# A change to a kernel

A Trainium2 kernel in Tile for eight cores. Each change is traced through the code before it is run; then its result is given, and at the end why.

## The inputs

From the reference program:

~~~python
kernel_name = 'mk_prb_d1_jaxref_r4_c800f6'
_drawn_inputs = setup_float32
def setup_float32(seed: int=0):
    np.random.seed(seed)
    _w = jnp.asarray
    def _L0_attn_setup():
        import jax, jax.numpy as jnp
        import numpy as np
        B, S, D = (2, 512, 256)
        N_HEADS, N_KV_HEADS = (16, 4)
        HEAD_DIM = D // N_HEADS
        KV_GROUPS = N_HEADS // N_KV_HEADS
        ROPE_BASE = 10000.0
        def _apply_rope(t, cos, sin):
            t1, t2 = jnp.split(t, 2, axis=-1)
            return jnp.concatenate([t1 * cos - t2 * sin, t1 * sin + t2 * cos], axis=-1)
        key = jax.random.key(0)
        ks = jax.random.split(key, 5)
        s = 0.02
        return {'x': jax.random.normal(ks[0], (B, S, D), dtype=jnp.float32), 'wq': jax.random.normal(ks[1], (D, D), dtype=jnp.float32) * s, 'wk': jax.random.normal(ks[2], (D, N_KV_HEADS * HEAD_DIM), dtype=jnp.float32) * s, 'wv': jax.random.normal(ks[3], (D, N_KV_HEADS * HEAD_DIM), dtype=jnp.float32) * s, 'wo': jax.random.normal(ks[4], (D, D), dtype=jnp.float32) * s}
    _L0_attn_in = _L0_attn_setup()
    def _L0_ffn_setup():
        import jax, jax.numpy as jnp
        import numpy as np
        B, N, D = (4, 512, 256)
        SPARSITY = 0.01
        key = jax.random.key(0)
        k1, k2, k3 = jax.random.split(key, 3)
        x = jax.random.normal(k1, (B, N, D), dtype=jnp.float32)
        spatial = jax.random.normal(k2, (D, D), dtype=jnp.float32) * 0.02
        freq = jnp.fft.fft(spatial, axis=-1)
        k = int(D * SPARSITY)
        mag = jnp.abs(freq)
        kth = jax.lax.top_k(mag, k)[0][:, -1:]
        w_sparse = jnp.where(mag >= kth, freq, 0.0 + 0j)
        bias = jax.random.normal(k3, (D,), dtype=jnp.float32) * 0.01
        return {'x': x, 'w_freq_real': jnp.real(w_sparse).astype(jnp.float32), 'w_freq_imag': jnp.imag(w_sparse).astype(jnp.float32), 'bias': bias}
    _L0_ffn_in = _L0_ffn_setup()
    _d = {'L0_attn_x': _L0_attn_in['x'], 'L0_attn_wq': _L0_attn_in['wq'], 'L0_attn_wk': _L0_attn_in['wk'], 'L0_attn_wv': _L0_attn_in['wv'], 'L0_attn_wo': _L0_attn_in['wo'], 'L0_ffn_w_freq_real': _L0_ffn_in['w_freq_real'], 'L0_ffn_w_freq_imag': _L0_ffn_in['w_freq_imag'], 'L0_ffn_bias': _L0_ffn_in['bias']}
    _x0 = _d['L0_attn_x']
    _d['L0_attn_x'] = jax.random.normal(jax.random.fold_in(jax.random.key(0), 1), (2, 2048, 256), dtype=_x0.dtype)
    del _x0
    return _d
def setup_float32(seed=0):
    import zlib
    import numpy as np
    out = dict(_drawn_inputs(seed))
    spreads = {}
    factors = {'L0_attn_wq': 8.0,
     'L0_attn_wk': 8.0,
     'L0_attn_wv': 8.0,
     'L0_attn_wo': 8.0,
     'L0_ffn_bias': 27.383}
    for name, (base, spread) in spreads.items():
        noise = np.random.default_rng([zlib.crc32(name.encode()), seed]).standard_normal(out[name].shape)
        drawn = base * np.exp(spread * noise) if base else spread * noise
        out[name] = jnp.asarray(drawn.astype(out[name].dtype))
    for name, factor in factors.items():
        out[name] = (out[name] * factor).astype(out[name].dtype)
    return out
def setup_inputs():
    return {k: jnp.asarray(v).astype(jnp.bfloat16) for k, v in setup_float32(0).items()}
~~~

## The kernel

This version passes the check below.

~~~python
import numpy as np
import ml_dtypes
from concourse import bass, mybir
F32 = mybir.dt.float32
BF = mybir.dt.bfloat16
ACT = mybir.ActivationFunctionType
ALU = mybir.AluOpType
SHIFT = 12.0
def input_shard_spec():
    return {"L0_attn_x": ("core_a", None, None)}
def _tables():
    S = 2048
    d = np.arange(32)
    inv = 1.0 / 10000.0 ** (np.arange(8) / 8.0)
    pos = np.arange(S)
    cs = np.zeros((128, S))
    for kv in range(4):
        for dd in range(16):
            a = pos * inv[dd % 8]
            cs[kv * 32 + dd] = np.cos(a)
            cs[kv * 32 + 16 + dd] = np.sin(a) * (-1.0 if dd < 8 else 1.0)
    csq = np.stack([cs[:, j::4] for j in range(4)])
    n = np.arange(256)
    ang = 2 * np.pi * np.outer(n, n) / 256.0
    dft = np.stack([np.cos(ang), np.sin(ang), -np.sin(ang)])
    p = np.arange(128)
    i = np.arange(32)
    mask = np.stack([(4 * i[None, :] + j >= p[:, None]) for j in range(4)]).astype(np.float32)
    dup = ((p[:, None] // 32 == p[None, :] // 32) & (p[:, None] % 16 == p[None, :] % 16)).astype(np.float32)
    ident = np.eye(128)
    sel = np.zeros((128, 4))
    for kv in range(4):
        sel[kv * 32 + 16, kv] = 1.0
    b = lambda a: np.ascontiguousarray(a.astype(ml_dtypes.bfloat16))
    small = np.concatenate([dup, ident, sel], axis=1)
    return b(cs), b(csq), b(dft), b(mask), b(small)
def kernel(tc, ins, outs):
    nc = tc.nc
    out = outs[0]
    x = ins["L0_attn_x"]
    cs_np, csq_np, dft_np, mask_np, small_np = _tables()
    cs_d = nc.inline_tensor(cs_np, name="cs_tab")
    csq_d = nc.inline_tensor(csq_np, name="csq_tab")
    dft_d = nc.inline_tensor(dft_np, name="dft_tab")
    mask_d = nc.inline_tensor(mask_np, name="mask_tab")
    small_d = nc.inline_tensor(small_np, name="small_tab")
    pid = nc.partition_id()
    j = pid % 4
    NG = 3
    groups = [list(range(8))]
    with tc.sbuf_pool(name="const", bufs=1) as cp, tc.sbuf_pool(name="work", bufs=3) as wp, tc.sbuf_pool(
        name="pt", bufs=3
    ) as pp, tc.psum_pool(name="ps", bufs=2) as ps, tc.psum_pool(name="pacc", bufs=1) as pa, tc.psum_pool(
        name="pmisc", bufs=1
    ) as pm:
        xt = cp.tile([128, 16, 256], BF, name="xt")
        xv = x[0].rearrange("(t p) d -> p t d", p=128)
        small = cp.tile([128, 260], BF, name="small")
        wq = cp.tile([128, 2, 256], BF, name="wq")
        wk = cp.tile([128, 2, 64], BF, name="wk")
        wv = cp.tile([128, 2, 64], BF, name="wv")
        cs = cp.tile([128, 2048], BF, name="cs")
        csq = cp.tile([128, 512], BF, name="csq")
        mask = cp.tile([128, 32], BF, name="mask")
        xo = cp.tile([128, 4, 256], BF, name="xo")
        bias = cp.tile([128, 256], BF, name="bias")
        woe = cp.tile([128, 4, 256], BF, name="woe")
        dft = cp.tile([128, 3, 2, 256], BF, name="dft")
        wf = cp.tile([128, 2, 2, 256], BF, name="wf")
        nc.sync.dma_start(out=xt[:, 0:4, :], in_=xv[:, 0:4, :])
        nc.scalar.dma_start(out=small[:], in_=small_d[:, :])
        nc.scalar.dma_start(out=wk[:], in_=ins["L0_attn_wk"].rearrange("(k p) n -> p k n", p=128))
        nc.scalar.dma_start(out=wq[:], in_=ins["L0_attn_wq"].rearrange("(k p) n -> p k n", p=128))
        nc.sync.dma_start(out=cs[:, 0:512], in_=cs_d[:, 0:512])
        nc.scalar.dma_start(out=wv[:], in_=ins["L0_attn_wv"].rearrange("(k p) n -> p k n", p=128))
        nc.sync.dma_start(out=csq[:], in_=csq_d[bass.ds(j, 1), :, :].rearrange("a p n -> p (a n)"))
        nc.sync.dma_start(out=mask[:], in_=mask_d[bass.ds(j, 1), :, :].rearrange("a p n -> p (a n)"))
        for c in range(1, 4):
            nc.sync.dma_start(out=xt[:, 4 * c : 4 * c + 4, :], in_=xv[:, 4 * c : 4 * c + 4, :])
            nc.sync.dma_start(out=cs[:, 512 * c : 512 * c + 512], in_=cs_d[:, 512 * c : 512 * c + 512])
        nc.sync.dma_start(
            out=xo[:],
            in_=x[0].rearrange("(c i j) d -> i c j d", j=4, i=128)[:, :, bass.ds(j, 1), :].rearrange(
                "i c a d -> i c (a d)"
            ),
        )
        nc.gpsimd.memset(woe[:], 0.0)
        wov = ins["L0_attn_wo"].rearrange("(g k d) n -> k d g n", g=4, k=4)
        for kv in range(4):
            nc.sync.dma_start(out=woe[kv * 32 : kv * 32 + 16, :, :], in_=wov[kv])
        for a in range(3):
            nc.sync.dma_start(out=dft[:, a], in_=dft_d[a].rearrange("(k p) n -> p k n", p=128))
        nc.sync.dma_start(out=wf[:, 0], in_=ins["L0_ffn_w_freq_real"].rearrange("(k p) n -> p k n", p=128))
        nc.sync.dma_start(out=wf[:, 1], in_=ins["L0_ffn_w_freq_imag"].rearrange("(k p) n -> p k n", p=128))
        nc.sync.dma_start(out=bias[:], in_=ins["L0_ffn_bias"].rearrange("(a n) -> a n", a=1).broadcast_to([128, 256]))
        dup = small[:, 0:128]
        ident = small[:, 128:256]
        sel = small[:, 256:260]
        eps = cp.tile([128, 1], F32, name="eps")
        nsh = cp.tile([128, 1], F32, name="nsh")
        nc.gpsimd.memset(eps[:], 1e-5)
        nc.gpsimd.memset(nsh[:], -SHIFT)
        vaug = cp.tile([128, 16, 4, 32], BF, name="vaug")
        nc.gpsimd.memset(vaug[:], 1.0)
        wke = cp.tile([128, 2, 4, 32], BF, name="wke")
        wqe = cp.tile([128, 2, 16, 32], BF, name="wqe")
        for src, dst, n in ((wk, wke, 4), (wq, wqe, 16)):
            sv = src[:].rearrange("p k (h d) -> p k h d", d=16)
            nc.vector.tensor_copy(dst[:, :, :, 0:16], sv)
            nc.vector.tensor_copy(dst[:, :, :, 16:24], sv[:, :, :, 8:16])
            nc.vector.tensor_copy(dst[:, :, :, 24:32], sv[:, :, :, 0:8])
        xnT = cp.tile([128, 2, 2048], BF, name="xnT")
        xnTo = cp.tile([128, 2, 512], BF, name="xnTo")
        KT = cp.tile([128, 2048], BF, name="KT")
        QT = cp.tile([128, 4, 4, 128], BF, name="QT")
        M = cp.tile([128, 2, 256], BF, name="M")
        xb = cp.tile([128, 4, 256], F32, name="xb")
        def prologue(c):
            mv = wp.tile([128, 4, 2], F32, name="mv")
            for tt in range(4):
                st = wp.tile([128, 6], F32, name="st")
                nc.vector.bn_stats(st[:], xt[:, 4 * c + tt, :])
                nc.vector.bn_aggr(mv[:, tt, :], st[:])
            rstd = wp.tile([128, 4], F32, name="rstd")
            nc.scalar.activation(rstd[:], mv[:, :, 1], ACT.Ln, bias=eps[:])
            nc.scalar.activation(rstd[:], rstd[:], ACT.Exp, scale=-0.5)
            tp = pm.tile([128, 2, 512], BF, name="misc")
            for tt in range(4):
                xn = wp.tile([128, 256], BF, name="xn")
                nc.vector.tensor_scalar(
                    out=xn[:],
                    in0=xt[:, 4 * c + tt, :],
                    scalar1=mv[:, tt, 0:1],
                    scalar2=rstd[:, tt : tt + 1],
                    op0=ALU.subtract,
                    op1=ALU.mult,
                )
                for k in range(2):
                    nc.tensor.transpose(
                        tp[:, k, tt * 128 : tt * 128 + 128], xn[:, k * 128 : k * 128 + 128], ident
                    )
            cols = slice(512 * c, 512 * c + 512)
            ev = nc.scalar.copy if c == 0 else nc.vector.tensor_copy
            ev(xnT[:, :, cols], tp[:])
            nc.gpsimd.tensor_copy(
                xnTo[:, :, 128 * c : 128 * c + 128],
                xnT[:, :, cols].rearrange("p k (i j) -> p k i j", j=4)[:, :, :, bass.ds(j, 1)].rearrange(
                    "p k i a -> p k (i a)"
                ),
            )
            kp = pm.tile([128, 512], F32, name="misc")
            for k in range(2):
                nc.tensor.matmul(
                    kp[:], lhsT=wke[:, k].rearrange("p h d -> p (h d)"), rhs=xnT[:, k, cols], start=k == 0, stop=k == 1
                )
            ka = wp.tile([128, 512], BF, name="ka")
            nc.vector.tensor_tensor(out=ka[:], in0=kp[:], in1=cs[:, cols], op=ALU.mult)
            kd = pm.tile([128, 512], F32, name="misc")
            nc.tensor.matmul(kd[:], lhsT=dup, rhs=ka[:], start=True, stop=True)
            ev(KT[:, cols], kd[:])
            qp = pm.tile([128, 4, 128], F32, name="misc")
            for g in range(4):
                for k in range(2):
                    nc.tensor.matmul(
                        qp[:, g, :],
                        lhsT=wqe[:, k, 4 * g : 4 * g + 4, :].rearrange("p h d -> p (h d)"),
                        rhs=xnTo[:, k, 128 * c : 128 * c + 128],
                        start=k == 0,
                        stop=k == 1,
                    )
            nc.vector.tensor_tensor(
                out=QT[:, c],
                in0=qp[:],
                in1=csq[:, 128 * c : 128 * c + 128].unsqueeze(1).broadcast_to([128, 4, 128]),
                op=ALU.mult,
            )
            vp = pm.tile([128, 4, 64], F32, name="misc")
            for tt in range(4):
                for k in range(2):
                    nc.tensor.matmul(
                        vp[:, tt, :],
                        lhsT=xnT[:, k, 512 * c + 128 * tt : 512 * c + 128 * tt + 128],
                        rhs=wv[:, k, :],
                        start=k == 0,
                        stop=k == 1,
                    )
            nc.vector.tensor_copy(
                vaug[:, 4 * c : 4 * c + 4, :, 0:16], vp[:].rearrange("p t (h d) -> p t h d", d=16)
            )
        def ffn_weights():
            nc.gpsimd.tensor_tensor(
                out=xb[:], in0=xo[:], in1=bias[:].unsqueeze(1).broadcast_to([128, 4, 256]), op=ALU.add
            )
            UT = wp.tile([128, 2, 2, 256], BF, name="UT")
            for part in range(2):
                for oc in range(2):
                    up = pm.tile([128, 256], F32, name="misc")
                    n = 0
                    for w_i, d_i in ((0, 0), (1, 1)) if part == 0 else ((1, 0), (0, 2)):
                        for k in range(2):
                            nc.tensor.matmul(
                                up[:],
                                lhsT=wf[:, w_i, k, oc * 128 : oc * 128 + 128],
                                rhs=dft[:, d_i, k, :],
                                start=n == 0,
                                stop=n == 3,
                            )
                            n += 1
                    nc.vector.tensor_copy(UT[:, part, oc, :], up[:])
            for nk in range(2):
                mp = pm.tile([128, 256], F32, name="misc")
                n = 0
                for part, d_i in ((0, 0), (1, 2)):
                    for oc in range(2):
                        nc.tensor.matmul(
                            mp[:],
                            lhsT=UT[:, part, oc, nk * 128 : nk * 128 + 128],
                            rhs=dft[:, d_i, oc, :],
                            start=n == 0,
                            stop=n == 3,
                        )
                        n += 1
                nc.vector.tensor_scalar(out=M[:, nk, :], in0=mp[:], scalar1=1.0 / 256, scalar2=None, op0=ALU.mult)
        def banks_of(c):
            full = []
            for t in range(4 * c + 1):
                for kv in range(4):
                    full.append([(t, kv, 0, 0)])
            for kv in range(4):
                full.append([(4 * c + 1, kv, 32, 0), (4 * c + 3, kv, 96, 384)])
            half = [[(4 * c + 2, kv, 64, 0)] for kv in range(4)]
            gs = [full[i : i + NG] for i in range(0, len(full), NG)]
            gs += [half[0:2], half[2:4]]
            return gs
        def attention(c):
            acc = pa.tile([128, 4, 128], F32, name="acc")
            last_t = 4 * c + 2
            for gi, g in enumerate(banks_of(c)):
                nb = len(g)
                w = 256 if len(g[0]) == 1 and g[0][0][2] == 64 else 512
                s = ps.tile([128, NG, 512], F32, name="S")
                for bi, segs in enumerate(g):
                    for t, kv, off, so in segs:
                        wg = 128 - off
                        nc.tensor.matmul(
                            s[:, bi, so : so + 4 * wg],
                            lhsT=KT[kv * 32 : kv * 32 + 32, t * 128 : t * 128 + 128],
                            rhs=QT[kv * 32 : kv * 32 + 32, c, :, off:128],
                            start=True,
                            stop=True,
                        )
                pt = pp.tile([128, NG, 512], BF, name="P")
                nc.scalar.activation(pt[:, 0:nb, 0:w], s[:, 0:nb, 0:w], ACT.Exp, bias=nsh[:], scale=0.25)
                for bi, segs in enumerate(g):
                    for t, kv, off, so in segs:
                        wg = 128 - off
                        if t >= 4 * c:
                            v = pt[:, bi, so : so + 4 * wg].rearrange("p (g w) -> p g w", g=4)[:, :, 0:32]
                            nc.vector.tensor_tensor(
                                out=v, in0=v, in1=mask[:].unsqueeze(1).broadcast_to([128, 4, 32]), op=ALU.mult
                            )
                for bi, segs in enumerate(g):
                    for t, kv, off, so in segs:
                        wg = 128 - off
                        nc.tensor.matmul(
                            acc[kv * 32 : kv * 32 + 32, :, off:128],
                            lhsT=vaug[:, t, kv, :],
                            rhs=pt[:, bi, so : so + 4 * wg].rearrange("p (g w) -> p g w", g=4),
                            start=t == 0,
                            stop=t == last_t,
                            skip_group_check=True,
                        )
            return acc
        def finish(c, acc):
            o = wp.tile([128, 4, 128], BF, name="o")
            nc.vector.tensor_copy(o[:], acc[:])
            lp = pm.tile([128, 4, 4], F32, name="misc")
            for g in range(4):
                nc.tensor.matmul(lp[:, g, :], lhsT=o[:, g, :], rhs=sel, start=True, stop=True)
            r32 = wp.tile([128, 4, 4], F32, name="r32")
            nc.vector.reciprocal(r32[:], lp[:])
            rb = wp.tile([128, 4, 4, 32], BF, name="rb")
            nc.vector.tensor_copy(rb[:], r32[:].unsqueeze(3).broadcast_to([128, 4, 4, 32]))
            bp = pm.tile([128, 4, 128], F32, name="misc")
            for g in range(4):
                nc.tensor.matmul(
                    bp[:, g, :],
                    lhsT=rb[:, g].rearrange("p k d -> p (k d)"),
                    rhs=ident,
                    start=True,
                    stop=True,
                )
            on = wp.tile([128, 4, 128], BF, name="on")
            nc.vector.tensor_tensor(out=on[:], in0=o[:], in1=bp[:], op=ALU.mult)
            op = pm.tile([128, 256], F32, name="misc")
            for k in range(2):
                nc.tensor.matmul(
                    op[:], lhsT=xnTo[:, k, 128 * c : 128 * c + 128], rhs=M[:, k, :], start=k == 0, stop=False
                )
            for g in range(4):
                nc.tensor.matmul(op[:], lhsT=on[:, g, :], rhs=woe[:, g, :], start=False, stop=g == 3)
            res = wp.tile([128, 256], BF, name="res", bufs=4)
            nc.vector.tensor_tensor(out=res[:], in0=op[:], in1=xb[:, c, :], op=ALU.add)
            every = cp.tile([128, 8, 256], BF, name=f"every{c}")
            with tc.collective(replica_groups=groups, shared_outs=[every[:]], sems=1) as cc:
                (recv,) = cc.sems
                inc = cc.remote_dma_broadcast_einops(every[:], res[:], remote_sem=recv, repeat="R p f -> S p R f")
                cc.wait_inc(recv, inc, acquire=[every[:]])
            for b in range(2):
                nc.sync.dma_start(
                    out=out[b, 512 * c : 512 * c + 512, :].rearrange("(i j) d -> i j d", j=4),
                    in_=every[:, 4 * b : 4 * b + 4, :],
                )
        prologue(0)
        for c in range(4):
            acc = attention(c)
            if c == 0:
                ffn_weights()
            if c < 3:
                prologue(c + 1)
            finish(c, acc)
~~~

## The check

Each version is built for the chip and then run in the instruction-level simulator with its race detector on. The run must end, and the outputs must be finite and agree with the reference within bounds. A version can fail by a data race, a semaphore race, a deadlock, NaN or inf, wrong values, a read of memory that it has not written, or a refusal by the build. The simulator fills memory that was never written with NaN and refuses most reads of bytes that still belong to an earlier tile. Tile gives a tile its slot at its first write; tiles of one tag take their slots in the order in which the code first writes them, while other ready work may be reordered; a deadlock over slots is found when the kernel is built. The race detector takes semaphore waits and drains, with what follows from them, as order. Queue order serves between TensorE's matmuls and transposes, except in the row-tile case below; on another engine it does not order a compute instruction's write after an earlier compute instruction's read, whatever the distance. It also counts as data races, when nothing orders them, two engines on one PSUM bank and 32-partition quadrant, reads included; two matmuls from different row tiles of one tiling mode into one bank and quadrant; and two Pool instructions in which different Q7 cores both read or both write the same 16 partitions, the cores being counted from each operand's start partition. A wait on an engine's compute instruction covers its earlier compute instructions. Most reads of SBUF or PSUM bytes last written under another tensor's name are refused, padding included.

## Change 1, to the kernel above

~~~diff
--- before.py
+++ after.py
@@ -3,6 +3,7 @@
 from concourse import bass, mybir
 F32 = mybir.dt.float32
 BF = mybir.dt.bfloat16
+HF = mybir.dt.float16
 ACT = mybir.ActivationFunctionType
 ALU = mybir.AluOpType
 SHIFT = 12.0
@@ -32,18 +33,21 @@
     for kv in range(4):
         sel[kv * 32 + 16, kv] = 1.0
     b = lambda a: np.ascontiguousarray(a.astype(ml_dtypes.bfloat16))
-    small = np.concatenate([dup, ident, sel], axis=1)
-    return b(cs), b(csq), b(dft), b(mask), b(small)
+    h = lambda a: np.ascontiguousarray(a.astype(np.float16))
+    small = np.concatenate([dup, ident], axis=1)
+    smallb = np.concatenate([ident, sel, mask[0] * 0], axis=1)
+    return h(cs), h(csq), b(dft), b(mask), h(small), b(smallb)
 def kernel(tc, ins, outs):
     nc = tc.nc
     out = outs[0]
     x = ins["L0_attn_x"]
-    cs_np, csq_np, dft_np, mask_np, small_np = _tables()
+    cs_np, csq_np, dft_np, mask_np, small_np, smallb_np = _tables()
     cs_d = nc.inline_tensor(cs_np, name="cs_tab")
     csq_d = nc.inline_tensor(csq_np, name="csq_tab")
     dft_d = nc.inline_tensor(dft_np, name="dft_tab")
     mask_d = nc.inline_tensor(mask_np, name="mask_tab")
     small_d = nc.inline_tensor(small_np, name="small_tab")
+    smallb_d = nc.inline_tensor(smallb_np, name="smallb_tab")
     pid = nc.partition_id()
     j = pid % 4
     NG = 3
@@ -53,174 +57,247 @@
     ) as pp, tc.psum_pool(name="ps", bufs=2) as ps, tc.psum_pool(name="pacc", bufs=1) as pa, tc.psum_pool(
         name="pmisc", bufs=1
     ) as pm:
+        vaug = cp.tile([128, 16, 4, 32], BF, name="vaug")
+        nc.vector.memset(vaug[:], 1.0)
+        woe = cp.tile([128, 4, 256], BF, name="woe")
+        eps = cp.tile([128, 1], F32, name="eps")
+        nsh = cp.tile([128, 1], F32, name="nsh")
+        mhalf = cp.tile([128, 4], F32, name="mhalf")
+        warm = cp.tile([128, 1], F32, name="warm")
+        nc.gpsimd.memset(eps[:], 1e-5)
+        nc.gpsimd.memset(nsh[:], -SHIFT)
+        nc.gpsimd.memset(mhalf[:], -0.5)
+        nc.scalar.activation(warm[:], eps[:], ACT.Sqrt, bias=eps[:])
+        nc.gpsimd.memset(woe[:], 0.0)
         xt = cp.tile([128, 16, 256], BF, name="xt")
         xv = x[0].rearrange("(t p) d -> p t d", p=128)
-        small = cp.tile([128, 260], BF, name="small")
+        small = cp.tile([128, 256], HF, name="small")
+        smallb = cp.tile([128, 164], BF, name="smallb")
         wq = cp.tile([128, 2, 256], BF, name="wq")
         wk = cp.tile([128, 2, 64], BF, name="wk")
         wv = cp.tile([128, 2, 64], BF, name="wv")
-        cs = cp.tile([128, 2048], BF, name="cs")
-        csq = cp.tile([128, 512], BF, name="csq")
+        cs = cp.tile([128, 2048], HF, name="cs")
+        csq = cp.tile([128, 512], HF, name="csq")
         mask = cp.tile([128, 32], BF, name="mask")
         xo = cp.tile([128, 4, 256], BF, name="xo")
         bias = cp.tile([128, 256], BF, name="bias")
-        woe = cp.tile([128, 4, 256], BF, name="woe")
         dft = cp.tile([128, 3, 2, 256], BF, name="dft")
         wf = cp.tile([128, 2, 2, 256], BF, name="wf")
-        nc.sync.dma_start(out=xt[:, 0:4, :], in_=xv[:, 0:4, :])
-        nc.scalar.dma_start(out=small[:], in_=small_d[:, :])
-        nc.scalar.dma_start(out=wk[:], in_=ins["L0_attn_wk"].rearrange("(k p) n -> p k n", p=128))
-        nc.scalar.dma_start(out=wq[:], in_=ins["L0_attn_wq"].rearrange("(k p) n -> p k n", p=128))
+        nc.sync.dma_start(out=xt[:, 0:2, :], in_=xv[:, 0:2, :])
+        nc.sync.dma_start(out=xt[:, 2:4, :], in_=xv[:, 2:4, :])
+        nc.sync.dma_start(out=wk[:], in_=ins["L0_attn_wk"].rearrange("(k p) n -> p k n", p=128))
+        nc.sync.dma_start(out=small[:], in_=small_d[:, :])
+        nc.sync.dma_start(out=wq[:], in_=ins["L0_attn_wq"].rearrange("(k p) n -> p k n", p=128))
         nc.sync.dma_start(out=cs[:, 0:512], in_=cs_d[:, 0:512])
-        nc.scalar.dma_start(out=wv[:], in_=ins["L0_attn_wv"].rearrange("(k p) n -> p k n", p=128))
+        nc.sync.dma_start(out=wv[:], in_=ins["L0_attn_wv"].rearrange("(k p) n -> p k n", p=128))
         nc.sync.dma_start(out=csq[:], in_=csq_d[bass.ds(j, 1), :, :].rearrange("a p n -> p (a n)"))
-        nc.sync.dma_start(out=mask[:], in_=mask_d[bass.ds(j, 1), :, :].rearrange("a p n -> p (a n)"))
         for c in range(1, 4):
             nc.sync.dma_start(out=xt[:, 4 * c : 4 * c + 4, :], in_=xv[:, 4 * c : 4 * c + 4, :])
+            if c == 1:
+                nc.sync.dma_start(out=mask[:], in_=mask_d[bass.ds(j, 1), :, :].rearrange("a p n -> p (a n)"))
             nc.sync.dma_start(out=cs[:, 512 * c : 512 * c + 512], in_=cs_d[:, 512 * c : 512 * c + 512])
+        nc.sync.dma_start(out=smallb[:], in_=smallb_d[:, :])
+        for a in range(3):
+            nc.sync.dma_start(out=dft[:, a], in_=dft_d[a].rearrange("(k p) n -> p k n", p=128))
+        nc.sync.dma_start(out=wf[:, 0], in_=ins["L0_ffn_w_freq_real"].rearrange("(k p) n -> p k n", p=128))
+        nc.sync.dma_start(out=wf[:, 1], in_=ins["L0_ffn_w_freq_imag"].rearrange("(k p) n -> p k n", p=128))
         nc.sync.dma_start(
             out=xo[:],
             in_=x[0].rearrange("(c i j) d -> i c j d", j=4, i=128)[:, :, bass.ds(j, 1), :].rearrange(
                 "i c a d -> i c (a d)"
             ),
         )
-        nc.gpsimd.memset(woe[:], 0.0)
         wov = ins["L0_attn_wo"].rearrange("(g k d) n -> k d g n", g=4, k=4)
         for kv in range(4):
             nc.sync.dma_start(out=woe[kv * 32 : kv * 32 + 16, :, :], in_=wov[kv])
-        for a in range(3):
-            nc.sync.dma_start(out=dft[:, a], in_=dft_d[a].rearrange("(k p) n -> p k n", p=128))
-        nc.sync.dma_start(out=wf[:, 0], in_=ins["L0_ffn_w_freq_real"].rearrange("(k p) n -> p k n", p=128))
-        nc.sync.dma_start(out=wf[:, 1], in_=ins["L0_ffn_w_freq_imag"].rearrange("(k p) n -> p k n", p=128))
-        nc.sync.dma_start(out=bias[:], in_=ins["L0_ffn_bias"].rearrange("(a n) -> a n", a=1).broadcast_to([128, 256]))
+        nc.sync.dma_start(
+            out=bias[:], in_=ins["L0_ffn_bias"].rearrange("(a n) -> a n", a=1).broadcast_to([128, 256])
+        )
         dup = small[:, 0:128]
         ident = small[:, 128:256]
-        sel = small[:, 256:260]
-        eps = cp.tile([128, 1], F32, name="eps")
-        nsh = cp.tile([128, 1], F32, name="nsh")
-        nc.gpsimd.memset(eps[:], 1e-5)
-        nc.gpsimd.memset(nsh[:], -SHIFT)
-        vaug = cp.tile([128, 16, 4, 32], BF, name="vaug")
-        nc.gpsimd.memset(vaug[:], 1.0)
+        identb = smallb[:, 0:128]
+        sel = smallb[:, 128:132]
         wke = cp.tile([128, 2, 4, 32], BF, name="wke")
         wqe = cp.tile([128, 2, 16, 32], BF, name="wqe")
         for src, dst, n in ((wk, wke, 4), (wq, wqe, 16)):
             sv = src[:].rearrange("p k (h d) -> p k h d", d=16)
-            nc.vector.tensor_copy(dst[:, :, :, 0:16], sv)
-            nc.vector.tensor_copy(dst[:, :, :, 16:24], sv[:, :, :, 8:16])
-            nc.vector.tensor_copy(dst[:, :, :, 24:32], sv[:, :, :, 0:8])
-        xnT = cp.tile([128, 2, 2048], BF, name="xnT")
-        xnTo = cp.tile([128, 2, 512], BF, name="xnTo")
-        KT = cp.tile([128, 2048], BF, name="KT")
-        QT = cp.tile([128, 4, 4, 128], BF, name="QT")
+            nc.gpsimd.tensor_copy(dst[:, :, :, 0:16], sv)
+            nc.gpsimd.tensor_copy(dst[:, :, :, 16:24], sv[:, :, :, 8:16])
+            nc.gpsimd.tensor_copy(dst[:, :, :, 24:32], sv[:, :, :, 0:8])
+        xnT = cp.tile([128, 2, 2048], HF, name="xnT")
+        xnTo = cp.tile([128, 2, 512], HF, name="xnTo")
+        KT = cp.tile([128, 2048], HF, name="KT")
+        QT = cp.tile([128, 4, 4, 128], HF, name="QT")
         M = cp.tile([128, 2, 256], BF, name="M")
-        xb = cp.tile([128, 4, 256], F32, name="xb")
+        xb = cp.tile([128, 4, 256], BF, name="xb")
+        base = cp.tile([128, 4, 256], F32, name="base")
+        mv = cp.tile([128, 16, 2], F32, name="mv")
+        rstd = cp.tile([128, 16], F32, name="rstd")
+        nmr = cp.tile([128, 16], F32, name="nmr")
+        def stats(c):
+            def go():
+                for t in range(4 * c, 4 * c + 4):
+                    st = wp.tile([128, 6], F32, name="st")
+                    nc.vector.bn_stats(st[:], xt[:, t, :])
+                    nc.vector.bn_aggr(mv[:, t, :], st[:])
+                ts = slice(4 * c, 4 * c + 4)
+                if c == 0:
+                    sd = wp.tile([128, 4], F32, name="sd")
+                    nc.scalar.activation(sd[:], mv[:, ts, 1], ACT.Sqrt, bias=eps[:])
+                    nc.scalar.activation(warm[:], eps[:], ACT.Exp)
+                    nc.vector.reciprocal(rstd[:, ts], sd[:])
+                    nc.vector.scalar_tensor_tensor(
+                        out=nmr[:, ts], in0=mv[:, ts, 0], scalar=-1.0, in1=rstd[:, ts], op0=ALU.mult, op1=ALU.mult
+                    )
+                else:
+                    ve = wp.tile([128, 4], F32, name="ve")
+                    nc.gpsimd.tensor_scalar(
+                        out=ve[:], in0=mv[:, ts, 1], scalar1=1e-5, scalar2=None, op0=ALU.add
+                    )
+                    nc.gpsimd.tensor_tensor(out=rstd[:, ts], in0=ve[:], in1=mhalf[:], op=ALU.pow)
+                    nm = wp.tile([128, 4], F32, name="nm")
+                    nc.gpsimd.tensor_scalar(
+                        out=nm[:], in0=mv[:, ts, 0], scalar1=-1.0, scalar2=None, op0=ALU.mult
+                    )
+                    nc.gpsimd.tensor_tensor(out=nmr[:, ts], in0=nm[:], in1=rstd[:, ts], op=ALU.mult)
+            return go
         def prologue(c):
-            mv = wp.tile([128, 4, 2], F32, name="mv")
-            for tt in range(4):
-                st = wp.tile([128, 6], F32, name="st")
-                nc.vector.bn_stats(st[:], xt[:, 4 * c + tt, :])
-                nc.vector.bn_aggr(mv[:, tt, :], st[:])
-            rstd = wp.tile([128, 4], F32, name="rstd")
-            nc.scalar.activation(rstd[:], mv[:, :, 1], ACT.Ln, bias=eps[:])
-            nc.scalar.activation(rstd[:], rstd[:], ACT.Exp, scale=-0.5)
-            tp = pm.tile([128, 2, 512], BF, name="misc")
-            for tt in range(4):
-                xn = wp.tile([128, 256], BF, name="xn")
-                nc.vector.tensor_scalar(
-                    out=xn[:],
-                    in0=xt[:, 4 * c + tt, :],
-                    scalar1=mv[:, tt, 0:1],
-                    scalar2=rstd[:, tt : tt + 1],
-                    op0=ALU.subtract,
-                    op1=ALU.mult,
+            st = {}
+            cols = slice(512 * c, 512 * c + 512)
+            def p_tile():
+                if c == 0:
+                    return ps.tile([128, NG, 512], F32, name="S")
+                return None
+            def norm():
+                tp = pm.tile([128, 2, 512], HF, name="misc")
+                for tt in range(4):
+                    t = 4 * c + tt
+                    xn = wp.tile([128, 256], HF, name="xn", bufs=4)
+                    if c == 0 and tt >= 2:
+                        nc.scalar.activation(
+                            xn[:], xt[:, t, :], ACT.Identity, bias=nmr[:, t : t + 1], scale=rstd[:, t : t + 1]
+                        )
+                    else:
+                        (nc.vector if c == 0 else nc.gpsimd).tensor_scalar(
+                            out=xn[:],
+                            in0=xt[:, t, :],
+                            scalar1=rstd[:, t : t + 1],
+                            scalar2=nmr[:, t : t + 1],
+                            op0=ALU.mult,
+                            op1=ALU.add,
+                        )
+                    for k in range(2):
+                        nc.tensor.transpose(tp[:, k, tt * 128 : tt * 128 + 128], xn[:, k * 128 : k * 128 + 128], ident)
+                if c == 0:
+                    nc.scalar.copy(xnT[:, 0, cols], tp[:, 0])
+                    nc.vector.tensor_copy(xnT[:, 1, cols], tp[:, 1])
+                else:
+                    nc.vector.tensor_copy(xnT[:, :, cols], tp[:])
+                nc.gpsimd.tensor_copy(
+                    xnTo[:, :, 128 * c : 128 * c + 128],
+                    xnT[:, :, cols].rearrange("p k (i j) -> p k i j", j=4)[:, :, :, bass.ds(j, 1)].rearrange(
+                        "p k i a -> p k (i a)"
+                    ),
                 )
-                for k in range(2):
-                    nc.tensor.transpose(
-                        tp[:, k, tt * 128 : tt * 128 + 128], xn[:, k * 128 : k * 128 + 128], ident
-                    )
-            cols = slice(512 * c, 512 * c + 512)
-            ev = nc.scalar.copy if c == 0 else nc.vector.tensor_copy
-            ev(xnT[:, :, cols], tp[:])
-            nc.gpsimd.tensor_copy(
-                xnTo[:, :, 128 * c : 128 * c + 128],
-                xnT[:, :, cols].rearrange("p k (i j) -> p k i j", j=4)[:, :, :, bass.ds(j, 1)].rearrange(
-                    "p k i a -> p k (i a)"
-                ),
-            )
-            kp = pm.tile([128, 512], F32, name="misc")
-            for k in range(2):
-                nc.tensor.matmul(
-                    kp[:], lhsT=wke[:, k].rearrange("p h d -> p (h d)"), rhs=xnT[:, k, cols], start=k == 0, stop=k == 1
-                )
-            ka = wp.tile([128, 512], BF, name="ka")
-            nc.vector.tensor_tensor(out=ka[:], in0=kp[:], in1=cs[:, cols], op=ALU.mult)
-            kd = pm.tile([128, 512], F32, name="misc")
-            nc.tensor.matmul(kd[:], lhsT=dup, rhs=ka[:], start=True, stop=True)
-            ev(KT[:, cols], kd[:])
-            qp = pm.tile([128, 4, 128], F32, name="misc")
-            for g in range(4):
+            def kproj():
+                st["S"] = p_tile()
+                kp = st["S"][:, 0] if c == 0 else pm.tile([128, 512], F32, name="misc")[:]
                 for k in range(2):
                     nc.tensor.matmul(
-                        qp[:, g, :],
-                        lhsT=wqe[:, k, 4 * g : 4 * g + 4, :].rearrange("p h d -> p (h d)"),
-                        rhs=xnTo[:, k, 128 * c : 128 * c + 128],
-                        start=k == 0,
-                        stop=k == 1,
-                    )
-            nc.vector.tensor_tensor(
-                out=QT[:, c],
-                in0=qp[:],
-                in1=csq[:, 128 * c : 128 * c + 128].unsqueeze(1).broadcast_to([128, 4, 128]),
-                op=ALU.mult,
-            )
-            vp = pm.tile([128, 4, 64], F32, name="misc")
-            for tt in range(4):
-                for k in range(2):
-                    nc.tensor.matmul(
-                        vp[:, tt, :],
-                        lhsT=xnT[:, k, 512 * c + 128 * tt : 512 * c + 128 * tt + 128],
-                        rhs=wv[:, k, :],
-                        start=k == 0,
-                        stop=k == 1,
-                    )
-            nc.vector.tensor_copy(
-                vaug[:, 4 * c : 4 * c + 4, :, 0:16], vp[:].rearrange("p t (h d) -> p t h d", d=16)
-            )
+                        kp, lhsT=wke[:, k].rearrange("p h d -> p (h d)"), rhs=xnT[:, k, cols], start=k == 0, stop=k == 1
+                    )
+                ka = wp.tile([128, 512], HF, name="ka")
+                nc.vector.tensor_tensor(out=ka[:], in0=kp, in1=cs[:, cols], op=ALU.mult)
+                st["ka"] = ka
+            def kdup():
+                kd = st["S"][:, 1] if c == 0 else pm.tile([128, 512], F32, name="misc")[:]
+                nc.tensor.matmul(kd, lhsT=dup, rhs=st["ka"][:], start=True, stop=True)
+                (nc.scalar.copy if c == 0 else nc.vector.tensor_copy)(KT[:, cols], kd)
+            def qproj():
+                qp = (st["S"][:, 2] if c == 0 else pm.tile([128, 512], F32, name="misc")[:]).rearrange(
+                    "p (g q) -> p g q", g=4
+                )
+                for g in range(4):
+                    for k in range(2):
+                        nc.tensor.matmul(
+                            qp[:, g, :],
+                            lhsT=wqe[:, k, 4 * g : 4 * g + 4, :].rearrange("p h d -> p (h d)"),
+                            rhs=xnTo[:, k, 128 * c : 128 * c + 128],
+                            start=k == 0,
+                            stop=k == 1,
+                        )
+                nc.vector.tensor_tensor(
+                    out=QT[:, c],
+                    in0=qp,
+                    in1=csq[:, 128 * c : 128 * c + 128].unsqueeze(1).broadcast_to([128, 4, 128]),
+                    op=ALU.mult,
+                )
+            def vproj():
+                vp = pm.tile([128, 4, 64], F32, name="misc")
+                for tt in range(4):
+                    for k in range(2):
+                        nc.tensor.matmul(
+                            vp[:, tt, :],
+                            lhsT=xnT[:, k, 512 * c + 128 * tt : 512 * c + 128 * tt + 128],
+                            rhs=wv[:, k, :],
+                            start=k == 0,
+                            stop=k == 1,
+                        )
+                nc.vector.tensor_copy(
+                    vaug[:, 4 * c : 4 * c + 4, :, 0:16], vp[:].rearrange("p t (h d) -> p t h d", d=16)
+                )
+            return [norm, kproj, kdup, qproj, vproj]
+        UT = cp.tile([128, 2, 2, 256], BF, name="UT")
         def ffn_weights():
-            nc.gpsimd.tensor_tensor(
-                out=xb[:], in0=xo[:], in1=bias[:].unsqueeze(1).broadcast_to([128, 4, 256]), op=ALU.add
-            )
-            UT = wp.tile([128, 2, 2, 256], BF, name="UT")
+            th = []
+            def xbadd():
+                nc.gpsimd.tensor_tensor(
+                    out=xb[:], in0=xo[:], in1=bias[:].unsqueeze(1).broadcast_to([128, 4, 256]), op=ALU.add
+                )
+            th.append(xbadd)
             for part in range(2):
-                for oc in range(2):
-                    up = pm.tile([128, 256], F32, name="misc")
+                def u_part(part=part):
+                    up = pm.tile([128, 2, 256], F32, name="misc")
+                    for oc in range(2):
+                        n = 0
+                        for w_i, d_i in ((0, 0), (1, 1)) if part == 0 else ((1, 0), (0, 2)):
+                            for k in range(2):
+                                nc.tensor.matmul(
+                                    up[:, oc],
+                                    lhsT=wf[:, w_i, k, oc * 128 : oc * 128 + 128],
+                                    rhs=dft[:, d_i, k, :],
+                                    start=n == 0,
+                                    stop=n == 3,
+                                )
+                                n += 1
+                    nc.vector.tensor_copy(UT[:, part], up[:])
+                th.append(u_part)
+            def m_part():
+                mp = pm.tile([128, 2, 256], F32, name="misc")
+                for nk in range(2):
                     n = 0
-                    for w_i, d_i in ((0, 0), (1, 1)) if part == 0 else ((1, 0), (0, 2)):
-                        for k in range(2):
+                    for part, d_i in ((0, 0), (1, 2)):
+                        for oc in range(2):
                             nc.tensor.matmul(
-                                up[:],
-                                lhsT=wf[:, w_i, k, oc * 128 : oc * 128 + 128],
-                                rhs=dft[:, d_i, k, :],
+                                mp[:, nk],
+                                lhsT=UT[:, part, oc, nk * 128 : nk * 128 + 128],
+                                rhs=dft[:, d_i, oc, :],
                                 start=n == 0,
                                 stop=n == 3,
                             )
                             n += 1
-                    nc.vector.tensor_copy(UT[:, part, oc, :], up[:])
-            for nk in range(2):
-                mp = pm.tile([128, 256], F32, name="misc")
-                n = 0
-                for part, d_i in ((0, 0), (1, 2)):
-                    for oc in range(2):
-                        nc.tensor.matmul(
-                            mp[:],
-                            lhsT=UT[:, part, oc, nk * 128 : nk * 128 + 128],
-                            rhs=dft[:, d_i, oc, :],
-                            start=n == 0,
-                            stop=n == 3,
-                        )
-                        n += 1
-                nc.vector.tensor_scalar(out=M[:, nk, :], in0=mp[:], scalar1=1.0 / 256, scalar2=None, op0=ALU.mult)
+                nc.vector.tensor_scalar(out=M[:], in0=mp[:], scalar1=1.0 / 256, scalar2=None, op0=ALU.mult)
+            th.append(m_part)
+            return th
+        def ffn(c):
+            def go():
+                fp = pm.tile([128, 256], F32, name="misc")
+                for k in range(2):
+                    nc.tensor.matmul(
+                        fp[:], lhsT=xnTo[:, k, 128 * c : 128 * c + 128], rhs=M[:, k, :], start=k == 0, stop=k == 1
+                    )
+                nc.vector.tensor_tensor(out=base[:, c, :], in0=fp[:], in1=xb[:, c, :], op=ALU.add)
+            return go
         def banks_of(c):
             full = []
             for t in range(4 * c + 1):
@@ -229,93 +306,127 @@
             for kv in range(4):
                 full.append([(4 * c + 1, kv, 32, 0), (4 * c + 3, kv, 96, 384)])
             half = [[(4 * c + 2, kv, 64, 0)] for kv in range(4)]
-            gs = [full[i : i + NG] for i in range(0, len(full), NG)]
-            gs += [half[0:2], half[2:4]]
+            gs = [(c, 512, full[i : i + NG]) for i in range(0, len(full), NG)]
+            gs += [(c, 256, half[0:2]), (c, 256, half[2:4])]
             return gs
-        def attention(c):
-            acc = pa.tile([128, 4, 128], F32, name="acc")
+        accs = {}
+        def qk(grp):
+            c, w, g = grp
+            s = ps.tile([128, NG, 512], F32, name="S")
+            for bi, segs in enumerate(g):
+                for t, kv, off, so in segs:
+                    wg = 128 - off
+                    nc.tensor.matmul(
+                        s[:, bi, so : so + 4 * wg],
+                        lhsT=KT[kv * 32 : kv * 32 + 32, t * 128 : t * 128 + 128],
+                        rhs=QT[kv * 32 : kv * 32 + 32, c, :, off:128],
+                        start=True,
+                        stop=True,
+                    )
+            return s
+        def soft(grp, s):
+            c, w, g = grp
+            if c not in accs:
+                accs[c] = pa.tile([128, 4, 128], F32, name="acc")
+            acc = accs[c]
+            nb = len(g)
             last_t = 4 * c + 2
-            for gi, g in enumerate(banks_of(c)):
-                nb = len(g)
-                w = 256 if len(g[0]) == 1 and g[0][0][2] == 64 else 512
-                s = ps.tile([128, NG, 512], F32, name="S")
-                for bi, segs in enumerate(g):
-                    for t, kv, off, so in segs:
-                        wg = 128 - off
-                        nc.tensor.matmul(
-                            s[:, bi, so : so + 4 * wg],
-                            lhsT=KT[kv * 32 : kv * 32 + 32, t * 128 : t * 128 + 128],
-                            rhs=QT[kv * 32 : kv * 32 + 32, c, :, off:128],
-                            start=True,
-                            stop=True,
+            pt = pp.tile([128, NG, 512], BF, name="P")
+            nc.scalar.activation(pt[:, 0:nb, 0:w], s[:, 0:nb, 0:w], ACT.Exp, bias=nsh[:], scale=0.25)
+            for bi, segs in enumerate(g):
+                for t, kv, off, so in segs:
+                    wg = 128 - off
+                    if t >= 4 * c:
+                        v = pt[:, bi, so : so + 4 * wg].rearrange("p (g w) -> p g w", g=4)[:, :, 0:32]
+                        nc.vector.tensor_tensor(
+                            out=v, in0=v, in1=mask[:].unsqueeze(1).broadcast_to([128, 4, 32]), op=ALU.mult
                         )
-                pt = pp.tile([128, NG, 512], BF, name="P")
-                nc.scalar.activation(pt[:, 0:nb, 0:w], s[:, 0:nb, 0:w], ACT.Exp, bias=nsh[:], scale=0.25)
-                for bi, segs in enumerate(g):
-                    for t, kv, off, so in segs:
-                        wg = 128 - off
-                        if t >= 4 * c:
-                            v = pt[:, bi, so : so + 4 * wg].rearrange("p (g w) -> p g w", g=4)[:, :, 0:32]
-                            nc.vector.tensor_tensor(
-                                out=v, in0=v, in1=mask[:].unsqueeze(1).broadcast_to([128, 4, 32]), op=ALU.mult
-                            )
-                for bi, segs in enumerate(g):
-                    for t, kv, off, so in segs:
-                        wg = 128 - off
-                        nc.tensor.matmul(
-                            acc[kv * 32 : kv * 32 + 32, :, off:128],
-                            lhsT=vaug[:, t, kv, :],
-                            rhs=pt[:, bi, so : so + 4 * wg].rearrange("p (g w) -> p g w", g=4),
-                            start=t == 0,
-                            stop=t == last_t,
-                            skip_group_check=True,
-                        )
-            return acc
-        def finish(c, acc):
-            o = wp.tile([128, 4, 128], BF, name="o")
-            nc.vector.tensor_copy(o[:], acc[:])
-            lp = pm.tile([128, 4, 4], F32, name="misc")
-            for g in range(4):
-                nc.tensor.matmul(lp[:, g, :], lhsT=o[:, g, :], rhs=sel, start=True, stop=True)
-            r32 = wp.tile([128, 4, 4], F32, name="r32")
-            nc.vector.reciprocal(r32[:], lp[:])
-            rb = wp.tile([128, 4, 4, 32], BF, name="rb")
-            nc.vector.tensor_copy(rb[:], r32[:].unsqueeze(3).broadcast_to([128, 4, 4, 32]))
-            bp = pm.tile([128, 4, 128], F32, name="misc")
-            for g in range(4):
-                nc.tensor.matmul(
-                    bp[:, g, :],
-                    lhsT=rb[:, g].rearrange("p k d -> p (k d)"),
-                    rhs=ident,
-                    start=True,
-                    stop=True,
-                )
-            on = wp.tile([128, 4, 128], BF, name="on")
-            nc.vector.tensor_tensor(out=on[:], in0=o[:], in1=bp[:], op=ALU.mult)
-            op = pm.tile([128, 256], F32, name="misc")
-            for k in range(2):
-                nc.tensor.matmul(
-                    op[:], lhsT=xnTo[:, k, 128 * c : 128 * c + 128], rhs=M[:, k, :], start=k == 0, stop=False
-                )
-            for g in range(4):
-                nc.tensor.matmul(op[:], lhsT=on[:, g, :], rhs=woe[:, g, :], start=False, stop=g == 3)
-            res = wp.tile([128, 256], BF, name="res", bufs=4)
-            nc.vector.tensor_tensor(out=res[:], in0=op[:], in1=xb[:, c, :], op=ALU.add)
-            every = cp.tile([128, 8, 256], BF, name=f"every{c}")
-            with tc.collective(replica_groups=groups, shared_outs=[every[:]], sems=1) as cc:
-                (recv,) = cc.sems
-                inc = cc.remote_dma_broadcast_einops(every[:], res[:], remote_sem=recv, repeat="R p f -> S p R f")
-                cc.wait_inc(recv, inc, acquire=[every[:]])
-            for b in range(2):
-                nc.sync.dma_start(
-                    out=out[b, 512 * c : 512 * c + 512, :].rearrange("(i j) d -> i j d", j=4),
-                    in_=every[:, 4 * b : 4 * b + 4, :],
-                )
-        prologue(0)
+            for bi, segs in enumerate(g):
+                for t, kv, off, so in segs:
+                    wg = 128 - off
+                    nc.tensor.matmul(
+                        acc[kv * 32 : kv * 32 + 32, :, off:128],
+                        lhsT=vaug[:, t, kv, :],
+                        rhs=pt[:, bi, so : so + 4 * wg].rearrange("p (g w) -> p g w", g=4),
+                        start=t == 0,
+                        stop=t == last_t,
+                        skip_group_check=True,
+                    )
+        def finish(c):
+            st = {}
+            def f1():
+                acc = accs[c]
+                o = wp.tile([128, 4, 128], BF, name="o")
+                nc.vector.tensor_copy(o[:], acc[:])
+                st["o"] = o
+            def f2():
+                o = st["o"]
+                lp = pm.tile([128, 4, 4], F32, name="misc")
+                for g in range(4):
+                    nc.tensor.matmul(lp[:, g, :], lhsT=o[:, g, :], rhs=sel, start=True, stop=True)
+                rb = wp.tile([128, 4, 4], F32, name="rb")
+                nc.vector.reciprocal(rb[:], lp[:])
+                rc = wp.tile([128, 4, 4, 32], BF, name="rc")
+                nc.vector.tensor_copy(rc[:], rb[:].unsqueeze(3).broadcast_to([128, 4, 4, 32]))
+                st["rc"] = rc
+            def f3():
+                o = st["o"]
+                bp = pm.tile([128, 4, 128], F32, name="misc")
+                for g in range(4):
+                    nc.tensor.matmul(
+                        bp[:, g, :],
+                        lhsT=st["rc"][:, g].rearrange("p k d -> p (k d)"),
+                        rhs=identb,
+                        start=True,
+                        stop=True,
+                    )
+                on = wp.tile([128, 4, 128], BF, name="on")
+                nc.vector.tensor_tensor(out=on[:], in0=o[:], in1=bp[:], op=ALU.mult)
+                st["on"] = on
+            def f4():
+                op = pm.tile([128, 256], F32, name="misc")
+                for g in range(4):
+                    nc.tensor.matmul(op[:], lhsT=st["on"][:, g, :], rhs=woe[:, g, :], start=g == 0, stop=g == 3)
+                res = wp.tile([128, 256], BF, name="res", bufs=4)
+                nc.vector.tensor_tensor(out=res[:], in0=op[:], in1=base[:, c, :], op=ALU.add)
+                every = cp.tile([128, 8, 256], BF, name=f"every{c}")
+                with tc.collective(replica_groups=groups, shared_outs=[every[:]], sems=1) as cc:
+                    (recv,) = cc.sems
+                    inc = cc.remote_dma_broadcast_einops(every[:], res[:], remote_sem=recv, repeat="R p f -> S p R f")
+                    cc.wait_inc(recv, inc, acquire=[every[:]])
+                for b in range(2):
+                    nc.sync.dma_start(
+                        out=out[b, 512 * c : 512 * c + 512, :].rearrange("(i j) d -> i j d", j=4),
+                        in_=every[:, 4 * b : 4 * b + 4, :],
+                    )
+            return [f1, f2, f3, f4]
+        stats(0)()
+        pro = [prologue(c) for c in range(4)]
+        for th in pro[0]:
+            th()
+        stats(1)()
+        bg = {0: pro[1] + [stats(2)], 1: ffn_weights() + [ffn(0)] + pro[2] + [stats(3), ffn(1)], 2: pro[3] + [ffn(2), ffn(3)], 3: []}
+        allg = [banks_of(c) for c in range(4)]
+        flat = [g for c in range(4) for g in allg[c]]
+        sq = qk(flat[0])
+        n = 0
         for c in range(4):
-            acc = attention(c)
-            if c == 0:
-                ffn_weights()
-            if c < 3:
-                prologue(c + 1)
-            finish(c, acc)
+            todo = list(bg[c])
+            if c > 0:
+                todo = finish(c - 1) + todo
+            per = -(-len(todo) // max(1, len(allg[c]) - 2))
+            for g in allg[c]:
+                nxt = qk(flat[n + 1]) if n + 1 < len(flat) and flat[n + 1][0] == c else None
+                soft(g, sq)
+                for _ in range(per):
+                    if todo:
+                        todo.pop(0)()
+                if nxt is None and n + 1 < len(flat):
+                    for th in todo:
+                        th()
+                    todo = []
+                    nxt = qk(flat[n + 1])
+                sq = nxt
+                n += 1
+        for th in finish(3):
+            th()
~~~

### Trace

1. The diff, hunk by hunk.
   - `HF` is float16. `_tables` returns `cs`, `csq` and `small` (256 columns) in fp16, and `smallb` (128+4+32 = 164 columns) in bf16.
   - `vaug`, `woe`, `eps`, `nsh`, `mhalf` and `warm` are created first. `vaug` is filled by VectorE, and a `Sqrt` on `warm` is added.
   - The DMAs are reordered, all now on sync.
   - The `wke`/`wqe` copies move to GpSimd. `xnT`, `xnTo`, `KT` and `QT` become fp16, and `xb` becomes bf16.
   - New const tiles: `base` [128,4,256] F32, `mv`, `rstd`, `nmr`, `UT`.
   - `stats(c)` uses Sqrt plus reciprocal for c=0, and a GpSimd `pow` otherwise.
   - `prologue(c)` becomes five closures. For c=0 the projections use the three banks of one "S" tile.
   - `ffn_weights` becomes four closures. `ffn(c)` writes `base[:, c, :]`.
   - Attention is split into `qk` and `soft`, with `accs` on pool `pa`. `finish(c)` is four closures, and `f4` adds `base[:, c, :]`.
   - The driver pops closures from `todo` between groups.

2. Tables and dtypes. `small` is [128,256] on both sides, and `smallb` is 164 wide on both sides. `identb` takes columns 0:128 and `sel` takes 128:132, matching the concatenation. The transposes take fp16 `xn` and fp16 `ident` into fp16 `tp`. A 1- or 2-byte transpose writes pairs of slots into aligned words; each run here is 128 elements starting at a multiple of 256 bytes, so every element lands in place. Several matmuls mix bf16 and fp16 (`wke` with `xnT`, `xnTo` with `M`). The Trainium skill does not state a ban on that mix, so a small build risk remains, as it does for `ALU.pow` on GpSimd.

3. PSUM count. "S" has 2 slots x 3 banks = 6, "acc" has 1 and "misc" has 1, giving 8. `tp` is 2 x 512 x 2 = 2048 bytes, one bank. `up` and `mp` are 2 x 256 x 4 = 2048 bytes, also one bank. Within `up`, the oc=0 group ends before oc=1 starts, and the second start clears bits, not data. The finished half therefore survives.

4. GpSimd operands. `ve`, `nm`, `mhalf`, `rstd`, `nmr`, `xt` and `xn` are all SBUF, as are `xnT`, `xo` and `bias`. No GpSimd instruction reads PSUM. `mhalf` is memset before `pow`. Cross-core reads between neighbouring Pool instructions do not arise, since all operands start at partition 0.

5. Writers of early tiles. `eps` is memset before the warm activation. `woe` is memset to zero, then four DMAs overwrite partitions kv*32..+16. `vaug` is set to 1.0 before each `vproj` overwrites columns 0:16, so column 16 stays 1.0 for `sel`. `warm` is written again by an Exp, which is harmless.

6. Slots in prologue(0). `kproj` takes S slot 0 and uses bank 0, `kdup` bank 1, `qproj` bank 2. Then `sq = qk(flat[0])` takes slot 1. The next `qk` takes slot 0, whose readers (`ka`, `KT`, `QT` evacuations) depend on nothing later. No cycle forms.

7. Does "acc" with one slot deadlock? At the first group of c=1, `soft` creates `accs[1]` and its first matmul precedes `f1` of finish(0) in code order. `f1` is `nc.vector.tensor_copy(o[:], acc[:])`, the last reader of `accs[0]`. It needs only the completed c=0 matmuls and an `o` slot (3 available). Nothing it needs comes from `accs[1]`, and other ready work may be scheduled ahead of the blocked matmul. The order can be met, provided the copy is moved forward as the check allows.

8. "misc" order. Every closure that creates a "misc" tile also evacuates it within the same closure, so tiles are filled and drained one after another. That holds for `norm`, `kproj`, `kdup`, `qproj`, `vproj`, `u_part`, `m_part`, `ffn`, `f2`, `f3` and `f4`. This closes.

9. Are the projections ready for attention? For c=0, `bg[0] = pro[1] + [stats(2)]` has 6 closures. `banks_of(0)` gives 8 full entries, so 3 groups plus 2 = 5. per = ceil(6/3) = 2, and after three groups all six have run. The first `qk` of c=1 is issued only after leftovers are flushed, so KT columns 512:1024 and `QT[:, 1]` are written by then.

10. Trip c=1. `allg[1]` has 20+4 = 24 full entries, 8 groups plus 2 = 10. `todo = finish(c - 1) + todo` puts f1,f2,f3,f4 of block 0 in front of `bg[1]`: xbadd, u_part, u_part, m_part, ffn(0), five of pro[2], stats(3), ffn(1). That is 16 closures, and per = ceil(16/8) = 2.
    - Group 0: f1, f2.
    - Group 1: f3, f4.
    - Group 2: xbadd, u_part(0).
    - Group 3: u_part(1), m_part.
    - Group 4: ffn(0), norm of pro[2].

11. Who writes `base[:, 0, :]` before `f4` of block 0 reads it? The reader is `nc.vector.tensor_tensor(out=res[:], in0=op[:], in1=base[:, c, :], op=ALU.add)` with c=0, issued in group 1. The only writer of `base` is `ffn(c)`: `out=base[:, c, :]`. `ffn(0)` is issued in group 4, and nothing in `bg[0]` or before the loop calls it. No memset touches `base`. In program order the read precedes every write to the whole tile. Dependence tracking would make the later write follow this read, so reordering cannot rescue it. The read finds bytes never written, in a tile that has had no first write to give it a slot.

12. Other blocks. At c=2, finish(1) reads `base[:, 1, :]`; ffn(1) was the last item of `bg[1]` and has run. At c=3, finish(2) reads the slice written by ffn(2) in `bg[2]`. finish(3) after the loop reads the one from ffn(3). Only block 0 is inverted. In the old kernel `ffn_weights()` ran before `finish(0, acc)`, so M and `xb` existed there.

13. Weighing. The mixed dtypes and `pow` are possible build refusals with no rule against them. The single "acc" slot closes by reordering. The read of `base[:, 0, :]` before its writer is certain on every schedule and every core. The forecast is a refused read of unwritten memory; were it let through, NaN would reach `res` and the output.

Verdict before the run: it reads memory that it has not written, or goes out of bounds (chance of passing: 3 in 100).

### Result

The version read memory that it had not written, or went out of bounds.

~~~text
concourse.bass_interp.WorkerFailure: Worker process crashed during simulation: 1 (exit code 1), 2 (exit code 1), 3 (exit code 1), 4 (exit code 1), 5 (exit code 1), 6 (exit code 1), 7 (exit code 1), 8 (exit code 1)
Worker 1 raised RuntimeError: Attempt to read data for sbuf tensor base_185 (id: 33) accessed memory that's uninitialized
(The other workers' errors are in this exception's `raised`, and on stderr.)
~~~

## Trying a fix

Step 11 found it: `base_185` in worker 1's message is the tile `base`, read by block 0's `f4` before `ffn(0)`; the same order crashed workers 1 to 8. The weight closures and `ffn(0)` must precede `finish(0)`; `bg[0]` places them there and leaves `f1` first in trip 1.

~~~diff
--- before.py
+++ after.py
@@ -406,5 +406,5 @@
             th()
         stats(1)()
-        bg = {0: pro[1] + [stats(2)], 1: ffn_weights() + [ffn(0)] + pro[2] + [stats(3), ffn(1)], 2: pro[3] + [ffn(2), ffn(3)], 3: []}
+        bg = {0: pro[1] + [stats(2)] + ffn_weights() + [ffn(0)], 1: pro[2] + [stats(3), ffn(1)], 2: pro[3] + [ffn(2), ffn(3)], 3: []}
         allg = [banks_of(c) for c in range(4)]
         flat = [g for c in range(4) for g in allg[c]]
~~~

`bg[0]` now holds 11 closures at 4 per group over 5 groups, so `M`, `xb` and `base[:, 0, :]` are written before trip 1. Trip 1 also has 11, at 2 per group, and later slices keep their order. No tile is added, and each "misc" tile still drains inside its closure. The version had already built with one "acc" slot. The remaining risk is a later fault that the first crash hid, such as precision in `xb` or a race. Chance of passing: 88 in 100.

The patched version passed the check.

The pass confirms that producing `base[:, 0, :]` before trip 1 is enough; the patched version was not run on a chip. The patch cures the fault by code order alone: Tile now sees the write of `base[:, 0, :]` before its read and orders the read after it. It gives up the spreading of the weight work into trip 1: trip 0 now pops 4 closures per group instead of 2. The try's "must precede `finish(0)`" is too strict: of its closures only `f4` reads `base`, so trip 1, ahead of `f4`, is another place. Worker 1's text alone is shown, so the same cause in workers 2 to 8 is inferred.

## Why change 1 failed

The rule that decides is the check's: a version can fail by a read of memory that it has not written, and VectorE's read of `base[:, 0, :]` as `in1` is such a read. Before the change no such tile existed: `finish` accumulated the `xnTo` by `M` product into `op` itself and then added `xb`. By the code a chip would be harmed too: `res` for block 0 would add leftover SBUF bytes in place of the FFN and residual term, and every core would broadcast it (not run).

The trace in hindsight. The forecast was right, by the true cause. Steps 10 and 11 decided it, and their counts hold. Step 1 is too wide in "the projections use the three banks": `kproj`, `kdup` and `qproj` do, while `vproj` takes a "misc" tile even for c=0; nothing turned on it. The build doubts of step 2 (mixed bf16 and fp16 matmuls, `ALU.pow` on GpSimd) are settled for this check, since the simulator was reached and the patched version passes with them. The single "acc" slot of step 7 is settled likewise. Step 11's remark that `base` had no slot at the read did not stop the build: the refusal came in the simulation, as a read of uninitialized bytes.

To carry over. When straight-line phases become closures popped from a work list, write out the popped order for each block and confirm that every producer, here `ffn(0)`, comes before the closure that reads its result, here `f4`.
